# A change to a kernel

A Trainium2 kernel in raw Bass. Each change is traced through the code before it is run; then its result is given, and at the end why.

## The inputs

From the reference program:

~~~python
kernel_name = 'mk_conv_seq_d2_conv_nchw128_r2_e094ff'
~~~

The reference program's inputs, by name, type and shape:

~~~text
x: float32 [32, 64, 56, 56]
L0_conv_w1: float32 [64, 64, 3, 3]
L0_conv_gamma1: float32 [64]
L0_conv_beta1: float32 [64]
L0_conv_w2: float32 [64, 64, 3, 3]
L0_conv_gamma2: float32 [64]
L0_conv_beta2: float32 [64]
L1_conv_a: float32 [64]
L1_conv_b: float32 [64]
L1_conv_alpha_table: float32 [32, 8]
L1_conv_mix: float32 [64, 8]
L1_conv_id_gain: float32 [64]
L1_conv_bias: float32 [64]
~~~

## The kernel

This version passes the check below. Parts that the changes do not touch are left out, as marked.

~~~python
from contextlib import ExitStack
import concourse.bass as bass
from concourse import mybir
F32 = mybir.dt.float32
F16 = mybir.dt.float16
BF16 = mybir.dt.bfloat16
I32 = mybir.dt.int32
U16 = mybir.dt.uint16
ALU = mybir.AluOpType
ACT = mybir.ActivationFunctionType
AX = mybir.AxisListType
N, C, H, W = 32, 64, 56, 56
P = 2 * C
PAIRS = N // 2
PX = H * W
HP, WP = H + 2, W + 2
TAPS = 9
ROWS = 7
TILE = ROWS * W
TILES = 4
BANDS = 2
BAND = H // BANDS
EARLY_TILES = 2
EARLY_ROWS = ((0, 15), (27, 43))
LATE_ROWS = ((15, 27), (43, H))
HB = BAND + 2
COUNTS = 2 * TILES
BANK = 512
EPS = 1e-5
SPLIT = 64.0
K = 32
R = 8
CHUNK = PX // 2
CHUNKS = 2 * PAIRS
SUB = CHUNK // 4
QUADS = 4
TABLES = 5
STEPS = 16
CENTRES = STEPS + 1
T_ABS, T_CUBE, T_SQ, T_LIN, T_VAL = range(TABLES)
SIGN_QUADS = (1, 2, 3)
VECTOR_QUADS = (0,)
GROUP = 32
BUFS = 4
COPIES = 256
SHIFT = 192.0
POINT = 2.0 ** 25
TOP = 33 * POINT - 128
WIDEN = 256.0
GAMMA1, BETA1, GAMMA2, BETA2, SP_A, SP_B, ID_GAIN, BIAS, N_PAR = range(9)
(BN1_S, BN1_B, BN2_S, BN2_B, U_S, U_B, U_FLOOR, U_LO, U_HI, NEG_B2, AMP, INV_AMP, CELL_B,
 N_CST) = range(14)
def wait_past(eng, sem, count):
    if not isinstance(count, int) or count > 0:
        eng.wait_ge(sem, count)
# ... lines 56 to 60 left out
def convolutions(nc, sem, keep, wts, par_dram, mix_t, alpha_t, x, y1, y2):
    with ExitStack() as ctx:
        def sb(name, shape, dt=F32):
            return ctx.enter_context(nc.sbuf_tensor(name, shape, dt))
        xin = [sb(f"xin{b}", [P, PX]) for b in range(2)]
        split = [[sb(f"split{b}{part}", [P, HP * WP], F16) for part in range(2)] for b in range(2)]
        band_split = [[sb(f"band_split{b}{part}", [P, 2 * HB * WP], F16) for part in range(2)] for b in range(2)]
        halo = [sb(f"halo{b}", [P, 2 * W]) for b in range(2)]
        yout = [sb(f"yout{b}", [P, PX]) for b in range(2)]
        stats = sb("stats", [P, PAIRS * COUNTS, 6])
        mv = sb("mv", [P, 2])
        mean2 = sb("mean2", [P, 2])
        tmp = sb("tmp", [P, 8])
        raw = [sb(f"w_raw{n}", [P, TAPS * C]) for n in range(2)]
        below = [sb(f"w_below{n}", [P, TAPS * C]) for n in range(2)]
# ... lines 76 to 92 left out
        dhi = sb("dhi", [P, 2, TABLES, QUADS])
        dlo = sb("dlo", [P, 2, TABLES, QUADS])
        acc = ctx.enter_context(nc.psum_tensor("acc", [P, 2 * TILES, BANK], F32))
        ps_small = acc[:, 2 * TILES - 1, TILE:BANK]
        par, cst, avg, thr = keep["par"], keep["cst"], keep["avg"], keep["thr"]
        w_loaded = [sem(f"w_loaded{n}") for n in range(2)]
        small_loaded = sem("small_loaded")
# ... lines 100 to 103 left out
        early_hi = sem("early_hi_done")
        early_lo = sem("early_lo_done")
        halo_hi = sem("halo_hi_done")
        halo_lo = sem("halo_lo_done")
        w_chain = sem("w_chain")
        w_ready = sem("first_weights_ready")
        second_weights_ready = sem("second_weights_ready")
# ... lines 111 to 114 left out
        tile_begun = sem("tile_begun")
        steps_ready = sem("steps_ready")
        chain = sem("table_chain")
        borders_clear = sem("borders_clear")
        band_borders_clear = sem("band_borders_clear")
        normed = sem("normed")
        hi_done = sem("hi_done")
        lo_done = sem("lo_done")
        tile_done = sem("tile_done")
        evacuated = sem("evacuated")
        counted = sem("counted")
        tail = sem("bn_chain")
        stats_ready = sem("stats_ready")
        mean_ready = sem("mean_ready")
        var_ready = sem("var_ready")
        root_ready = sem("root_ready")
        bn_ready = sem("bn_ready")
        spline_ready = sem("spline_constants_ready")
# ... lines 133 to 135 left out
        def inner(t, first, end):
            return t[:, :].rearrange("p (h w) -> p h w", h=HP)[:, 1 + first:1 + end, 1:W + 1]
        def rows(t, first, end):
            return t[:, :].rearrange("p (h w) -> p h w", h=H)[:, first:end, :]
        def pieces(g, conv):
            if isinstance(g, int) and g == 0:
                return [(True, first, end) for first, end in EARLY_ROWS] + [(False, first, end) for first, end in LATE_ROWS]
            return [(False, 0, H)]
        def late(g):
            return g + 2
        def lo_late(g, conv):
            return g + 2 if conv == 0 else PAIRS + 1 + 2 * (g - PAIRS + 1)
        def bands(t):
            return t[:, :].rearrange("p (r h w) -> p r h w", r=2, h=HB)
        def band_inner(t):
            return bands(t)[:, :, 1:1 + BAND, 1:W + 1]
        def halo_row(t, band):
            own = slice(band * C, (band + 1) * C)
            row = HB - 1 if band == 0 else 0
            return bands(t)[own, :, row, 1:W + 1]
        def halo_of(t, band):
            return t[band * C:(band + 1) * C, :].rearrange("p (r w) -> p r w", r=2)
# ... lines 158 to 163 left out
        def is_last(n):
            return n in (half_rounds - 1, 2 * half_rounds - 1)
        @block.sync
        def _(sp):
            for first, end in EARLY_ROWS:
                sp.dma_start(xin[0][:, first * W:end * W], x[0][:, first * W:end * W]).then_inc(early_loaded, 16)
            for half in range(2):
                sp.dma_start(raw[0][half * C:(half + 1) * C, :], wts[0]).then_inc(w_loaded[0], 16)
            for first, end in LATE_ROWS:
                sp.dma_start(xin[0][:, first * W:end * W], x[0][:, first * W:end * W]).then_inc(late_loaded, 16)
            sp.dma_start(xin[1][:, :], x[1]).then_inc(loaded[1], 16)
            for half in range(2):
                sp.dma_start(raw[1][half * C:(half + 1) * C, :], wts[1]).then_inc(w_loaded[1], 16)
                sp.dma_start(par[half * C:(half + 1) * C, :], par_dram).then_inc(small_loaded, 16)
                sp.dma_start(mix_sb[:, half * C:(half + 1) * C], mix_t).then_inc(small_loaded, 16)
# ... lines 179 to 224 left out
        def _(pool):
            done = [0]
            def link(ins):
                done[0] += 1
                ins.then_inc(pool_chain, 1)
                pool.wait_ge(pool_chain, done[0])
            link(pool.memset(avg[:, :], 0.0))
            for base in (0, -C, C):
                link(pool.affine_select(out=avg[:, :], in_=avg[:, :], compare_op=ALU.not_equal, fill=0.5,
                                        base=base, pattern=[[-1, P]], channel_multiplier=1))
            pool.memset(tmp[:, 7:8], 0.0).then_inc(averaging_ready, 1)
            link(pool.memset(ident4[:, :], 0.0))
            for g in range(4):
                link(pool.affine_select(out=ident4[:, :], in_=ident4[:, :], compare_op=ALU.not_equal, fill=1.0,
                                        base=-g * GROUP, pattern=[[-1, GROUP]], channel_multiplier=1))
            link(pool.memset(cst[:, CELL_B:CELL_B + 1], SHIFT - 0.5 + 2.0 ** -10))
            for q in range(QUADS):
                for g in range(4):
                    above = SHIFT + 1 + 2 * (4 * q + g)
                    link(pool.memset(thr[g * GROUP:(g + 1) * GROUP, q:q + 1],
                                     0.5 - above if q in SIGN_QUADS else above))
                    link(pool.memset(keep["above"][g * GROUP:(g + 1) * GROUP, q:q + 1], above))
            pool.wait_ge(w_loaded[1], 32)
            link(pool.tensor_scalar(below[1][:, :], raw[1][:, :], 0.0, None, ALU.is_lt))
            link(pool.tensor_scalar(signs[1][:, :], raw[1][:, :], 0.0, None, ALU.is_gt))
            link(pool.tensor_tensor(signs[1][:, :], signs[1][:, :], below[1][:, :], ALU.subtract))
            pool.wait_ge(w_chain, 2)
            for part in range(2):
                pool.tensor_scalar(keep["w"][1][part][:, :], signs[1][:, :], row_scale[:, part:part + 1],
                                   None, ALU.mult).then_inc(second_weights_ready, 1)
            pool.wait_ge(steps_ready, 1)
            for t in range(TABLES):
                for half in range(2):
                    for q in range(QUADS):
                        for part, d in enumerate((dhi, dlo)):
                            link(pool.tensor_scalar(keep["diag"][part][:, half, t, q, :], ident4[:, :],
                                                    d[:, half, t, q:q + 1], None, ALU.mult))
        @block.scalar
        def _(act):
            def hi_parts(g, b, i, conv):
                if not (isinstance(g, int) and g < 2):
                    act.wait_ge(tile_done, TILES * (g - 1))
                if conv == 1:
                    act.wait_ge(loaded[b], 16 * (half_rounds - 1 + b) + 48 * (i - half_rounds + 1))
                    normed_so_far = 2 * (g - PAIRS)
                    for t in (xin[b], halo[b]):
                        act.activation(t[:, :], t[:, :], ACT.Relu, bias=cst[:, BN1_B:BN1_B + 1],
                                       scale=cst[:, BN1_S:BN1_S + 1]).then_inc(normed, 1)
                    act.wait_ge(normed, normed_so_far + 2)
                    for band in range(BANDS):
                        act.activation(halo_row(band_split[b][0], band), halo_of(halo[b], band),
                                       ACT.Identity, scale=1.0 / SPLIT).then_inc(halo_hi, 1)
                    act.activation(band_inner(band_split[b][0]),
                                   xin[b][:, :].rearrange("p (r h w) -> p r h w", r=2, h=BAND),
                                   ACT.Identity, scale=1.0 / SPLIT).then_inc(hi_done, 1)
                    return
                for early, first, end in pieces(g, conv):
                    if early:
                        act.wait_ge(early_loaded, 32)
                    elif isinstance(g, int) and g == 0:
                        act.wait_ge(late_loaded, 32)
                    else:
                        act.wait_ge(loaded[b], 16 * i + 16 * b)
                    act.activation(inner(split[b][0], first, end), rows(xin[b], first, end),
                                   ACT.Identity, scale=1.0 / SPLIT).then_inc(early_hi if early else hi_done, 1)
            def evacuate(g, b, i, conv):
                wait_past(act, stored[b], 16 * i)
                wait_past(act, counted, COUNTS * (g - 1))
                for part in range(2):
                    act.wait_ge(tile_done, TILES * g + 2 * part + 2)
                    act.activation(yout[b][:, :].rearrange("p (r k x) -> p k r x", r=2, k=TILES)[:, 2 * part:2 * part + 2],
                                   acc[:, 4 * part:4 * part + 4, 0:TILE].rearrange("p (k r) x -> p k r x", r=2),
                                   ACT.Copy).then_inc(evacuated, 1)
            def convolve(conv):
                start = conv * half_rounds
                hi_parts(2 * start, 0, start, conv)
                def body(i, n):
                    hi_parts(2 * i + 1, 1, i, conv)
                    evacuate(2 * i, 0, i, conv)
                    if not is_last(n):
                        hi_parts(2 * i + 2, 0, i + 1, conv)
                    evacuate(2 * i + 1, 1, i, conv)
                rounds(act, conv, body)
                act.wait_ge(var_ready, conv + 1)
                act.activation(tmp[:, 2:3], tmp[:, 1:2], ACT.Sqrt).then_inc(root_ready, 1)
                act.wait_ge(bn_ready, conv + 1)
                if conv == 1:
                    act.wait_ge(spline_ready, 2)
            act.wait_ge(w_chain, 1)
            act.activation(tmp[:, 5:6], row_scale[:, 0:1], ACT.Identity)
            convolve(0)
            convolve(1)
        @block.vector
        def _(dve):
            count = {w_chain: 0, chain: 0, tail: 0}
            def link(ins, of):
                count[of] += 1
                ins.then_inc(of, 1)
                dve.wait_ge(of, count[of])
            for part, scale in enumerate((SPLIT, 1.0)):
                link(dve.memset(row_scale[:, part:part + 1], scale), w_chain)
            for t in (*split[0], *split[1]):
                image = t[:, :].rearrange("p (h w) -> p h w", h=HP)
                dve.memset(image[:, 0:HP:HP - 1, :], 0.0).then_inc(borders_clear, 1)
                dve.memset(image[:, 1:H + 1, 0:WP:WP - 1], 0.0).then_inc(borders_clear, 1)
            def clear_bands():
                for t in (*band_split[0], *band_split[1]):
                    for r in range(2):
                        image = bands(t)[:, r]
                        dve.memset(image[0:C, 0:1, 1:W + 1], 0.0).then_inc(band_borders_clear, 1)
                        dve.memset(image[C:P, HB - 1:HB, 1:W + 1], 0.0).then_inc(band_borders_clear, 1)
                        dve.memset(image[:, :, 0:WP:WP - 1], 0.0).then_inc(band_borders_clear, 1)
            dve.wait_ge(w_loaded[0], 32)
            link(dve.tensor_scalar(below[0][:, :], raw[0][:, :], 0.0, None, ALU.is_lt), w_chain)
            link(dve.scalar_tensor_tensor(out=signs[0][:, :], in0=raw[0][:, :], scalar=0.0, in1=below[0][:, :],
# ... lines 340 to 343 left out
            def lo_parts(g, b, conv):
                if conv == 1:
                    for band in range(BANDS):
                        dve.wait_ge(halo_hi, 2 * (g - PAIRS) + band + 1)
                        dve.scalar_tensor_tensor(out=halo_row(band_split[b][1], band),
                                                 in0=halo_row(band_split[b][0], band), scalar=-SPLIT,
                                                 in1=halo_of(halo[b], band), op0=ALU.mult,
                                                 op1=ALU.add).then_inc(halo_lo, 1)
                    dve.wait_ge(hi_done, late(g))
                    for r in range(2):
                        image = xin[b][:, r * CHUNK:(r + 1) * CHUNK].rearrange("p (h w) -> p h w", h=BAND)
                        dve.scalar_tensor_tensor(out=band_inner(band_split[b][1])[:, r],
                                                 in0=band_inner(band_split[b][0])[:, r], scalar=-SPLIT, in1=image,
                                                 op0=ALU.mult, op1=ALU.add).then_inc(lo_done, 1)
                    return
                for early, first, end in pieces(g, conv):
                    if early:
                        dve.wait_ge(early_hi, 1 + EARLY_ROWS.index((first, end)))
                    elif (first, end) in LATE_ROWS:
                        dve.wait_ge(hi_done, late(g) - 1 + LATE_ROWS.index((first, end)))
                    else:
                        dve.wait_ge(hi_done, late(g))
                    dve.scalar_tensor_tensor(out=inner(split[b][1], first, end), in0=inner(split[b][0], first, end),
                                             scalar=-SPLIT, in1=rows(xin[b], first, end), op0=ALU.mult,
                                             op1=ALU.add).then_inc(early_lo if early else lo_done, 1)
            def take_stats(g, b, base):
                for t in range(COUNTS):
                    part, r, k = t // 4, t // 2 % 2, t // 4 * 2 + t % 2
                    dve.wait_ge(evacuated, 2 * g + 1 + part)
                    own = slice((r * TILES + k) * TILE, (r * TILES + k + 1) * TILE)
                    dve.bn_stats(stats[:, bass.ds(COUNTS * (g - base) + t, 1), :], yout[b][:, own]).then_inc(counted, 1)
            def copy_table():
                dve.wait_ge(table_ready, 1)
                dve.tensor_copy(ctl[:, :, 2:K + 2],
                                ps_small[:, 0:3 * K].rearrange("p (l k) -> p l k", l=3)).then_inc(table_copied, 1)
            def normalised_tables():
                def col(c):
                    return cst[:, c:c + 1]
# ... lines 382 to 421 left out
                link(dve.tensor_tensor(keep["first"][:, :], keep["plain"][:, :], halves[:, :], ALU.add), chain)
# ... lines 423 to 431 left out
                def col(c):
                    return cst[:, c:c + 1]
# ... lines 434 to 444 left out
            def spline_constants():
                def col(c):
                    return cst[:, c:c + 1]
                t = tmp[:, 6:7]
                dve.wait_ge(bn_ready, 2)
                link(dve.tensor_scalar(col(NEG_B2), col(BN2_B), -1.0, None, ALU.mult), tail)
                link(dve.tensor_tensor(t, col(U_S), col(BN2_B), ALU.mult), tail)
                link(dve.tensor_tensor(col(U_B), t, col(U_FLOOR), ALU.add), tail)
                link(dve.tensor_tensor(t, par[:, ID_GAIN:ID_GAIN + 1], col(BN2_B), ALU.mult), tail)
                link(dve.tensor_tensor(t, t, par[:, BIAS:BIAS + 1], ALU.add), tail)
                link(dve.tensor_tensor(t, t, col(INV_AMP), ALU.mult), tail)
                for name in ("first", "plain"):
                    first = keep[name][:, T_VAL:T_VAL + 1]
                    dve.tensor_tensor(first, first, t, ALU.add).then_inc(spline_ready, 1)
                dve.wait_ge(spline_ready, 2)
            def norm(conv, s, gamma):
                dve.wait_ge(counted, (conv + 1) * PAIRS * COUNTS)
                dve.bn_aggr(mv[:, :], stats[:, :, :]).then_inc(stats_ready, 1)
                dve.wait_ge(mean_ready, conv + 1)
                link(dve.tensor_copy(mean2[:, :], ps_small[:, 96:98]), tail)
                link(dve.tensor_tensor(tmp[:, 0:1], mv[:, 0:1], mean2[:, 0:1], ALU.subtract), tail)
                link(dve.tensor_tensor(tmp[:, 0:1], tmp[:, 0:1], tmp[:, 0:1], ALU.mult), tail)
                link(dve.tensor_scalar(tmp[:, 0:1], tmp[:, 0:1], EPS, None, ALU.add), tail)
                dve.tensor_tensor(tmp[:, 1:2], tmp[:, 0:1], mean2[:, 1:2], ALU.add).then_inc(var_ready, 1)
                dve.wait_ge(root_ready, conv + 1)
                root, r, t = tmp[:, 2:3], tmp[:, 3:4], tmp[:, 4:5]
                link(dve.reciprocal(r, root), tail)
                link(dve.tensor_tensor(t, r, r, ALU.mult), tail)
                link(dve.tensor_tensor(t, t, tmp[:, 1:2], ALU.mult), tail)
                link(dve.tensor_scalar(t, t, -0.5, 1.5, ALU.mult, ALU.add), tail)
                link(dve.tensor_tensor(r, r, t, ALU.mult), tail)
                scale, bias = cst[:, s:s + 1], cst[:, s + 1:s + 2]
                link(dve.tensor_tensor(scale, r, par[:, gamma:gamma + 1], ALU.mult), tail)
                link(dve.tensor_tensor(t, mean2[:, 0:1], scale, ALU.mult), tail)
                dve.tensor_tensor(bias, par[:, gamma + 1:gamma + 2], t, ALU.subtract).then_inc(bn_ready, 1)
            for conv, (s, gamma) in enumerate(((BN1_S, GAMMA1), (BN2_S, GAMMA2))):
                base = conv * PAIRS
                lo_parts(base, 0, conv)
                def body(i, n):
                    lo_parts(2 * i + 1, 1, conv)
                    take_stats(2 * i, 0, base)
                    if n == half_rounds:
                        steps()
                    if n == 0:
                        copy_table()
                        normalised_tables()
                        clear_bands()
                    if not is_last(n):
                        lo_parts(2 * i + 2, 0, conv)
                    take_stats(2 * i + 1, 1, base)
                    if n == 0:
                        coefficients()
                    if n == half_rounds:
                        position_constants()
# ... lines 499 to 502 left out
        def _(pe):
            def spline_tables():
                pe.wait_ge(small_loaded, 13 * 16)
                pe.wait_ge(evacuated, 2)
                for l, mix in enumerate((mix_sb[:, :], mix_by_group[:, 0, :], mix_by_group[:, 1, :])):
                    mm = pe.matmul(ps_small[:, l * K:(l + 1) * K], mix, alpha_sb[:, :], start=True, stop=True)
                mm.then_inc(table_ready, 1)
            def conv_pair(g, b, weights, conv):
                apart = len(pieces(g, conv)) > 1
                if apart:
                    pe.wait_ge(early_lo, 2)
                else:
                    if conv == 1:
                        pe.wait_ge(halo_lo, 2 * (g - PAIRS) + 2)
                    pe.wait_ge(lo_done, lo_late(g, conv))
                with_tables = isinstance(g, int) and g == 1
                for k in range(TILES):
                    if apart and k == EARLY_TILES:
                        pe.wait_ge(lo_done, lo_late(g, conv))
                    if with_tables and k == 1:
                        spline_tables()
                    if with_tables and k == TILES - 1:
                        pe.wait_ge(table_copied, 1)
                    wait_past(pe, evacuated, 2 * (g - 1) + 1 + (k >= 2))
                    pe.sem_inc(tile_begun, 1)
                    for tap in range(TAPS):
                        dy, dx = divmod(tap, 3)
                        for part in range(2):
                            for r in range(2):
                                own = slice(r * C, (r + 1) * C)
                                for h in range(2):
                                    if conv == 0:
                                        first = h * BAND + k * ROWS + dy
                                        image = split[b][part][:, :].rearrange("p (h w) -> p h w", h=HP)
                                    else:
                                        first = k * ROWS + dy
                                        image = bands(band_split[b][part])[:, h]
                                    mm = pe.matmul(acc[h * C:(h + 1) * C, 2 * k + r, 0:TILE],
                                                   weights[part][own, tap * C:(tap + 1) * C],
                                                   image[own, first:first + ROWS, dx:dx + W],
                                                   start=(tap == 0 and part == 0),
                                                   stop=(tap == TAPS - 1 and part == 1))
                    mm.then_inc(tile_done, 1)
            pe.wait_ge(w_ready, 2)
            pe.wait_ge(borders_clear, 8)
            for conv in range(2):
                def body(i, n):
                    for b in range(2):
                        conv_pair(2 * i + b, b, keep["w"][conv], conv)
                rounds(pe, conv, body)
                pe.wait_ge(stats_ready, conv + 1)
                if conv == 0:
                    pe.wait_ge(band_borders_clear, 24)
                    pe.wait_ge(averaging_ready, 1)
                    pe.wait_ge(second_weights_ready, 2)
                pe.matmul(ps_small[:, 96:98], avg[:, :], mv[:, :], start=True, stop=True).then_inc(mean_ready, 1)
def spline(nc, sem, keep, y2, x, out):
    with ExitStack() as ctx:
        def sb(name, shape, dt=F32):
            return ctx.enter_context(nc.sbuf_tensor(name, shape, dt))
# ... lines 563 to 569 left out
        tab = [ctx.enter_context(nc.psum_tensor(f"tab{s}", [P, 4, BANK], F32)) for s in range(2)]
        cst, par, thr, first = keep["cst"], keep["par"], keep["thr"], keep["first"]
# ... lines 572 to 612 left out
        def _(sp):
            def part(t, i, b):
                return in_front(sp, t[2 * i + b // 2][:, (b % 2) * CHUNK:(b % 2 + 1) * CHUNK])
            def load(i, b):
                c = BUFS * i + b
                ysrc = part(y2, i, b)
                xsrc = part(x, i, b)
                before, free = in_front(sp, c - 1), in_front(sp, 16 * (i + b // BUFS))
                wait_past(sp, offset_ready, before)
                wait_past(sp, cell_ready, before)
                sp.dma_start(place[b % 2][:, :], ysrc).then_inc(y_loaded[b % 2], 16)
                wait_past(sp, stored[b % BUFS], free)
                sp.dma_start(lin[b % BUFS][:, :], xsrc).then_inc(x_loaded[b % BUFS], 16)
            def spread(i, b):
                c = BUFS * i + b
                made, used = in_front(sp, c + 1), in_front(sp, vector_masks(c - 2))
                used_signs = in_front(sp, sign_masks(c - 2))
                sp.wait_ge(cell_ready, made)
                wait_past(sp, mask_ready, used)
                wait_past(sp, sign_mask_ready, used_signs)
                first_two = isinstance(c, int) and c < 2
                for g in range(2 if first_two else 4):
                    for j in range(4):
                        sp.dma_start(cell4[b % 2][g * GROUP:(g + 1) * GROUP, j, :],
                                     cell[b % 2][j * GROUP:(j + 1) * GROUP, :]).then_inc(copied[b % 2], 16)
            def store(i, b):
                dst = part(out, i, b)
                made = in_front(sp, BUFS * i + b + 1)
                sp.wait_ge(whole, made)
                sp.dma_start(dst, lin[b % BUFS][:, :]).then_inc(stored[b % BUFS], 16)
            spread(0, 0)
            load(0, 2)
            spread(0, 1)
            def body(i, b, n):
                if exists(n, b - 1):
                    store(i, b - 1)
                if exists(n, b + 3):
                    load(i, b + 3)
                if exists(n, b + 2):
                    spread(i, b + 2)
            rounds(sp, body)
            store(CHUNKS // BUFS - 1, BUFS - 1)
            for b in range(BUFS):
                sp.wait_ge(stored[b], 16 * (CHUNKS // BUFS))
        @block.scalar
        def _(act):
            def position(i, b):
                act.wait_ge(sum_ready, BUFS * i + b + 1)
                act.activation(place[b % 2][:, :], lin[b % BUFS][:, :], ACT.Identity, bias=cc(U_B),
                               scale=cc(U_S)).then_inc(place_ready, 1)
            def cells(i, b):
                act.wait_ge(fixed_ready, BUFS * i + b + 1)
                wait_past(act, copied[b % 2], 256 * (2 * i + b // 2))
                upper = place[b % 2][:, :].bitcast(U16)[:, 1:2 * CHUNK:2]
                act.activation(cell[b % 2][:, :], upper, ACT.Identity, bias=cc(CELL_B),
                               scale=2.0 ** -9).then_inc(cell_ready, 1)
            def spread(i, b):
                act.wait_ge(cell_ready, BUFS * i + b + 1)
                for g in range(2, 4):
                    for j in range(4):
                        act.dma_start(cell4[b % 2][g * GROUP:(g + 1) * GROUP, j, :],
                                      cell[b % 2][j * GROUP:(j + 1) * GROUP, :]).then_inc(copied[b % 2], 16)
            def sides(i, b):
                c = BUFS * i + b
                act.wait_ge(offset_ready, c + 1)
                wait_past(act, cubes_ready, c)
                act.activation(side[:, :], offset[b % 2][:, :], ACT.Abs, scale=1 / POINT).then_inc(side_ready, 1)
            def sign_mask(i, b, q):
                act.wait_ge(copied[b % 2], 256 * (2 * i + b // 2 + 1))
                wait_past(act, table_ready, TABLES * (BUFS * i + b - 1))
                act.activation(mask[b % 2][q][:, :, :], cell4[b % 2][:, :, :], ACT.Sign,
                               bias=thr[:, q:q + 1]).then_inc(sign_mask_ready, 1)
            position(0, 0)
            cells(0, 0)
            spread(0, 0)
            position(0, 1)
            cells(0, 1)
            spread(0, 1)
            sides(0, 0)
            def body(i, b, n):
                following, after = exists(n, b + 1), exists(n, b + 2)
                if after:
                    position(i, b + 2)
                if following:
                    sign_mask(i, b + 1, SIGN_QUADS[0])
                if after:
                    cells(i, b + 2)
                if following:
                    sign_mask(i, b + 1, SIGN_QUADS[1])
                    sign_mask(i, b + 1, SIGN_QUADS[2])
                    sides(i, b + 1)
            rounds(act, body)
# ... lines 705 to 806 left out
        def _(pe):
            def table(i, b, t):
                c = BUFS * i + b
                wait_past(pe, table_used, TABLES * c + t - 1)
                for q in range(QUADS):
                    if t == 0 and isinstance(c, int) and c == 0:
                        pe.wait_ge(mask_ready, q + 1)
                    elif t == 0 and q in SIGN_QUADS:
                        pe.wait_ge(sign_mask_ready, sign_masks(c - 1) + SIGN_QUADS.index(q) + 1)
                    elif t == 0:
                        pe.wait_ge(mask_ready, vector_masks(c - 1) + VECTOR_QUADS.index(q) + 1)
                    for sub in range(4):
                        for part in range(2):
                            for j in range(4):
                                mm = pe.matmul(tab[(b + t) % 2][j * GROUP:(j + 1) * GROUP, sub, 0:SUB],
                                               keep["diag"][part][:, j % 2, t, q, :],
                                               mask[b % 2][q][:, j, sub * SUB:(sub + 1) * SUB],
                                               start=(q == 0 and part == 0),
                                               stop=(q == QUADS - 1 and part == 1))
                mm.then_inc(table_ready, 1)
            def body(i, b, n):
                for t in range(TABLES):
                    table(i, b, t)
            for i in range(CHUNKS // BUFS):
                for b in range(BUFS):
                    body(i, b, i)
def build(nc, x, w1, w2, par_dram, mix_t, alpha_t, out):
    y1 = nc.dram_tensor("y1_scratch", (PAIRS, P, PX), F32).ap()
    y2 = nc.dram_tensor("y2_scratch", (PAIRS, P, PX), F32).ap()
    x_pairs = x.rearrange("(j a) c h w -> j (a c) (h w)", a=2)
    out_pairs = out.rearrange("(j a) c h w -> j (a c) (h w)", a=2)
    with ExitStack() as ctx:
        def sb(name, shape, dt=F32):
            return ctx.enter_context(nc.sbuf_tensor(name, shape, dt))
        def sem(name):
            return ctx.enter_context(nc.semaphore(name))
        keep = {
            "par": sb("par_sb", [P, N_PAR]),
            "cst": sb("cst", [P, N_CST]),
            "avg": sb("avg", [P, P]),
            "thr": sb("thr", [P, QUADS]),
            "first": sb("first", [P, TABLES]),
# ... lines 849 to 859 left out
def kernel(x, L0_conv_w1, L0_conv_gamma1, L0_conv_beta1, L0_conv_w2, L0_conv_gamma2, L0_conv_beta2,
# ... lines 861 to 874 left out
    args = [nc.dram_tensor("in_" + name, a.shape, F32, kind="ExternalInput").ap() for name, a in arrays.items()]
    out = nc.dram_tensor("out", (N, C, H, W), F32, kind="ExternalOutput").ap()
# ... lines 877 to 880 left out
~~~

## The check

Each version is built for the chip and then run in the instruction-level simulator with its race detector on. The run must end, and the outputs must be finite and agree with the reference within bounds. A version can fail by a data race, a semaphore race, a deadlock, NaN or inf, wrong values, a read of memory that it has not written, or a refusal by the build. The simulator fills memory that was never written with NaN and refuses most reads of bytes that still belong to an earlier tile. The race detector takes semaphore waits and drains, with what follows from them, as order. Queue order serves between TensorE's matmuls and transposes, except in the row-tile case below; on another engine it does not order a compute instruction's write after an earlier compute instruction's read, whatever the distance. It also counts as data races, when nothing orders them, two engines on one PSUM bank and 32-partition quadrant, reads included; two matmuls from different row tiles of one tiling mode into one bank and quadrant; and two Pool instructions in which different Q7 cores both read or both write the same 16 partitions, the cores being counted from each operand's start partition. A wait on an engine's compute instruction covers its earlier compute instructions. Most reads of SBUF or PSUM bytes last written under another tensor's name are refused, padding included.

## Change 1, to the kernel above

~~~diff
--- before.py
+++ after.py
@@ -23,6 +23,7 @@
 EARLY_TILES = 2
 EARLY_ROWS = ((0, 15), (27, 43))
 LATE_ROWS = ((15, 27), (43, H))
+BAND_PIECES = ((0, 15), (15, BAND))
 HB = BAND + 2
 COUNTS = 2 * TILES
 BANK = 512
@@ -69,6 +70,10 @@
         yout = [sb(f"yout{b}", [P, PX]) for b in range(2)]
         stats = sb("stats", [P, PAIRS * COUNTS, 6])
         mv = sb("mv", [P, 2])
+        most = sb("mean_var_of_most", [P, 2])
+        most_scaled = sb("scaled_mean_var_of_most", [P, 2])
+        rest = sb("mean_var_of_rest", [P, 2])
+        apart2 = sb("between", [P, 2])
         mean2 = sb("mean2", [P, 2])
         tmp = sb("tmp", [P, 8])
         raw = [sb(f"w_raw{n}", [P, TAPS * C]) for n in range(2)]
@@ -93,6 +98,7 @@
         dhi = sb("dhi", [P, 2, TABLES, QUADS])
         dlo = sb("dlo", [P, 2, TABLES, QUADS])
         acc = ctx.enter_context(nc.psum_tensor("acc", [P, 2 * TILES, BANK], F32))
+        ps_mean = acc[:, 0, TILE:TILE + 2]
         ps_small = acc[:, 2 * TILES - 1, TILE:BANK]
         par, cst, avg, thr = keep["par"], keep["cst"], keep["avg"], keep["thr"]
         w_loaded = [sem(f"w_loaded{n}") for n in range(2)]
@@ -118,6 +124,8 @@
         borders_clear = sem("borders_clear")
         band_borders_clear = sem("band_borders_clear")
         normed = sem("normed")
+        band_early_hi = sem("early_band_hi_done")
+        band_early_lo = sem("early_band_lo_done")
         hi_done = sem("hi_done")
         lo_done = sem("lo_done")
         tile_done = sem("tile_done")
@@ -141,6 +149,8 @@
             if isinstance(g, int) and g == 0:
                 return [(True, first, end) for first, end in EARLY_ROWS] + [(False, first, end) for first, end in LATE_ROWS]
             return [(False, 0, H)]
+        def split_up(g, conv):
+            return isinstance(g, int) and g == conv * PAIRS
         def late(g):
             return g + 2
         def lo_late(g, conv):
@@ -167,8 +177,6 @@
         def _(sp):
             for first, end in EARLY_ROWS:
                 sp.dma_start(xin[0][:, first * W:end * W], x[0][:, first * W:end * W]).then_inc(early_loaded, 16)
-            for half in range(2):
-                sp.dma_start(raw[0][half * C:(half + 1) * C, :], wts[0]).then_inc(w_loaded[0], 16)
             for first, end in LATE_ROWS:
                 sp.dma_start(xin[0][:, first * W:end * W], x[0][:, first * W:end * W]).then_inc(late_loaded, 16)
             sp.dma_start(xin[1][:, :], x[1]).then_inc(loaded[1], 16)
@@ -244,6 +252,17 @@
                     link(pool.memset(thr[g * GROUP:(g + 1) * GROUP, q:q + 1],
                                      0.5 - above if q in SIGN_QUADS else above))
                     link(pool.memset(keep["above"][g * GROUP:(g + 1) * GROUP, q:q + 1], above))
+            cleared = [0]
+            def clear(region):
+                cleared[0] += 1
+                pool.memset(region, 0.0).then_inc(band_borders_clear, 1)
+                pool.wait_ge(band_borders_clear, cleared[0])
+            for t in (*band_split[0], *band_split[1]):
+                for r in range(2):
+                    image = bands(t)[:, r]
+                    clear(image[0:C, 0:1, 1:W + 1])
+                    clear(image[C:P, HB - 1:HB, 1:W + 1])
+                    clear(image[:, :, 0:WP:WP - 1])
             pool.wait_ge(w_loaded[1], 32)
             link(pool.tensor_scalar(below[1][:, :], raw[1][:, :], 0.0, None, ALU.is_lt))
             link(pool.tensor_scalar(signs[1][:, :], raw[1][:, :], 0.0, None, ALU.is_gt))
@@ -259,14 +278,33 @@
                         for part, d in enumerate((dhi, dlo)):
                             link(pool.tensor_scalar(keep["diag"][part][:, half, t, q, :], ident4[:, :],
                                                     d[:, half, t, q:q + 1], None, ALU.mult))
+        def x_bands(b, first, end):
+            return xin[b][:, :].rearrange("p (r h w) -> p r h w", r=2, h=BAND)[:, :, first:end]
+        def split_bands(b, part, first, end):
+            return band_inner(band_split[b][part])[:, :, first:end]
         @block.scalar
         def _(act):
+            def first_bands(b):
+                for early, (first, end) in zip((True, False), BAND_PIECES):
+                    for t in (x_bands(b, first, end), halo[b][:, :]) if early else (x_bands(b, first, end),):
+                        act.activation(t, t, ACT.Relu, bias=cst[:, BN1_B:BN1_B + 1],
+                                       scale=cst[:, BN1_S:BN1_S + 1]).then_inc(normed, 1)
+                    act.wait_ge(normed, 2 if early else 3)
+                    if early:
+                        for band in range(BANDS):
+                            act.activation(halo_row(band_split[b][0], band), halo_of(halo[b], band),
+                                           ACT.Identity, scale=1.0 / SPLIT).then_inc(halo_hi, 1)
+                    act.activation(split_bands(b, 0, first, end), x_bands(b, first, end), ACT.Identity,
+                                   scale=1.0 / SPLIT).then_inc(band_early_hi if early else hi_done, 1)
             def hi_parts(g, b, i, conv):
                 if not (isinstance(g, int) and g < 2):
                     act.wait_ge(tile_done, TILES * (g - 1))
                 if conv == 1:
                     act.wait_ge(loaded[b], 16 * (half_rounds - 1 + b) + 48 * (i - half_rounds + 1))
-                    normed_so_far = 2 * (g - PAIRS)
+                    if split_up(g, conv):
+                        first_bands(b)
+                        return
+                    normed_so_far = 2 * (g - PAIRS) + 1
                     for t in (xin[b], halo[b]):
                         act.activation(t[:, :], t[:, :], ACT.Relu, bias=cst[:, BN1_B:BN1_B + 1],
                                        scale=cst[:, BN1_S:BN1_S + 1]).then_inc(normed, 1)
@@ -291,6 +329,8 @@
                 wait_past(act, stored[b], 16 * i)
                 wait_past(act, counted, COUNTS * (g - 1))
                 for part in range(2):
+                    if isinstance(g, int) and g % PAIRS == PAIRS - 1:
+                        act.wait_ge(counted, COUNTS * g + 4 * part + 4)
                     act.wait_ge(tile_done, TILES * g + 2 * part + 2)
                     act.activation(yout[b][:, :].rearrange("p (r k x) -> p k r x", r=2, k=TILES)[:, 2 * part:2 * part + 2],
                                    acc[:, 4 * part:4 * part + 4, 0:TILE].rearrange("p (k r) x -> p k r x", r=2),
@@ -310,6 +350,8 @@
                 act.wait_ge(bn_ready, conv + 1)
                 if conv == 1:
                     act.wait_ge(spline_ready, 2)
+            for half in range(2):
+                act.dma_start(raw[0][half * C:(half + 1) * C, :], wts[0]).then_inc(w_loaded[0], 16)
             act.wait_ge(w_chain, 1)
             act.activation(tmp[:, 5:6], row_scale[:, 0:1], ACT.Identity)
             convolve(0)
@@ -327,13 +369,6 @@
                 image = t[:, :].rearrange("p (h w) -> p h w", h=HP)
                 dve.memset(image[:, 0:HP:HP - 1, :], 0.0).then_inc(borders_clear, 1)
                 dve.memset(image[:, 1:H + 1, 0:WP:WP - 1], 0.0).then_inc(borders_clear, 1)
-            def clear_bands():
-                for t in (*band_split[0], *band_split[1]):
-                    for r in range(2):
-                        image = bands(t)[:, r]
-                        dve.memset(image[0:C, 0:1, 1:W + 1], 0.0).then_inc(band_borders_clear, 1)
-                        dve.memset(image[C:P, HB - 1:HB, 1:W + 1], 0.0).then_inc(band_borders_clear, 1)
-                        dve.memset(image[:, :, 0:WP:WP - 1], 0.0).then_inc(band_borders_clear, 1)
             dve.wait_ge(w_loaded[0], 32)
             link(dve.tensor_scalar(below[0][:, :], raw[0][:, :], 0.0, None, ALU.is_lt), w_chain)
             link(dve.scalar_tensor_tensor(out=signs[0][:, :], in0=raw[0][:, :], scalar=0.0, in1=below[0][:, :],
@@ -349,6 +384,15 @@
                                                  in0=halo_row(band_split[b][0], band), scalar=-SPLIT,
                                                  in1=halo_of(halo[b], band), op0=ALU.mult,
                                                  op1=ALU.add).then_inc(halo_lo, 1)
+                    if split_up(g, conv):
+                        for early, (first, end) in zip((True, False), BAND_PIECES):
+                            dve.wait_ge(band_early_hi if early else hi_done, 1 if early else late(g))
+                            for r in range(2):
+                                dve.scalar_tensor_tensor(out=split_bands(b, 1, first, end)[:, r],
+                                                         in0=split_bands(b, 0, first, end)[:, r], scalar=-SPLIT,
+                                                         in1=x_bands(b, first, end)[:, r], op0=ALU.mult,
+                                                         op1=ALU.add).then_inc(band_early_lo if early else lo_done, 1)
+                        return
                     dve.wait_ge(hi_done, late(g))
                     for r in range(2):
                         image = xin[b][:, r * CHUNK:(r + 1) * CHUNK].rearrange("p (h w) -> p h w", h=BAND)
@@ -366,6 +410,16 @@
                     dve.scalar_tensor_tensor(out=inner(split[b][1], first, end), in0=inner(split[b][0], first, end),
                                              scalar=-SPLIT, in1=rows(xin[b], first, end), op0=ALU.mult,
                                              op1=ALU.add).then_inc(early_lo if early else lo_done, 1)
+            def take_last_stats(g, base):
+                for t in range(COUNTS):
+                    k, r = divmod(t, 2)
+                    dve.wait_ge(tile_done, TILES * g + k + 1)
+                    dve.bn_stats(stats[:, COUNTS * (g - base) + t, :], acc[:, 2 * k + r, 0:TILE]).then_inc(counted, 1)
+            def most_of_stats(conv):
+                dve.wait_ge(counted, (conv * PAIRS + PAIRS - 1) * COUNTS)
+                link(dve.bn_aggr(most[:, :], stats[:, 0:(PAIRS - 1) * COUNTS, :]), tail)
+                link(dve.tensor_scalar(most_scaled[:, :], most[:, :], 1 - 1 / PAIRS, None, ALU.mult), tail)
+                link(dve.tensor_scalar(most_scaled[:, 1:2], most_scaled[:, 1:2], EPS, None, ALU.add), tail)
             def take_stats(g, b, base):
                 for t in range(COUNTS):
                     part, r, k = t // 4, t // 2 % 2, t // 4 * 2 + t % 2
@@ -447,36 +501,44 @@
                     return cst[:, c:c + 1]
                 t = tmp[:, 6:7]
                 dve.wait_ge(bn_ready, 2)
+                link(dve.scalar_tensor_tensor(out=col(U_B), in0=col(U_S), scalar=col(BN2_B), in1=col(U_FLOOR),
+                                              op0=ALU.mult, op1=ALU.add), tail)
                 link(dve.tensor_scalar(col(NEG_B2), col(BN2_B), -1.0, None, ALU.mult), tail)
-                link(dve.tensor_tensor(t, col(U_S), col(BN2_B), ALU.mult), tail)
-                link(dve.tensor_tensor(col(U_B), t, col(U_FLOOR), ALU.add), tail)
-                link(dve.tensor_tensor(t, par[:, ID_GAIN:ID_GAIN + 1], col(BN2_B), ALU.mult), tail)
-                link(dve.tensor_tensor(t, t, par[:, BIAS:BIAS + 1], ALU.add), tail)
-                link(dve.tensor_tensor(t, t, col(INV_AMP), ALU.mult), tail)
+                link(dve.scalar_tensor_tensor(out=t, in0=par[:, ID_GAIN:ID_GAIN + 1], scalar=col(BN2_B),
+                                              in1=par[:, BIAS:BIAS + 1], op0=ALU.mult, op1=ALU.add), tail)
                 for name in ("first", "plain"):
                     first = keep[name][:, T_VAL:T_VAL + 1]
-                    dve.tensor_tensor(first, first, t, ALU.add).then_inc(spline_ready, 1)
+                    dve.scalar_tensor_tensor(out=first, in0=t, scalar=col(INV_AMP), in1=first, op0=ALU.mult,
+                                             op1=ALU.add).then_inc(spline_ready, 1)
                 dve.wait_ge(spline_ready, 2)
             def norm(conv, s, gamma):
                 dve.wait_ge(counted, (conv + 1) * PAIRS * COUNTS)
-                dve.bn_aggr(mv[:, :], stats[:, :, :]).then_inc(stats_ready, 1)
+                link(dve.bn_aggr(rest[:, :], stats[:, (PAIRS - 1) * COUNTS:PAIRS * COUNTS, :]), tail)
+                gap, square = apart2[:, 0:1], apart2[:, 1:2]
+                link(dve.tensor_tensor(gap, rest[:, 0:1], most[:, 0:1], ALU.subtract), tail)
+                link(dve.scalar_tensor_tensor(out=mv[:, :], in0=rest[:, :], scalar=1 / PAIRS, in1=most_scaled[:, :],
+                                              op0=ALU.mult, op1=ALU.add), tail)
+                link(dve.scalar_tensor_tensor(out=square, in0=gap, scalar=(PAIRS - 1) / PAIRS ** 2, in1=gap,
+                                              op0=ALU.mult, op1=ALU.mult), tail)
+                dve.tensor_tensor(mv[:, 1:2], mv[:, 1:2], square, ALU.add).then_inc(stats_ready, 1)
                 dve.wait_ge(mean_ready, conv + 1)
-                link(dve.tensor_copy(mean2[:, :], ps_small[:, 96:98]), tail)
-                link(dve.tensor_tensor(tmp[:, 0:1], mv[:, 0:1], mean2[:, 0:1], ALU.subtract), tail)
-                link(dve.tensor_tensor(tmp[:, 0:1], tmp[:, 0:1], tmp[:, 0:1], ALU.mult), tail)
-                link(dve.tensor_scalar(tmp[:, 0:1], tmp[:, 0:1], EPS, None, ALU.add), tail)
-                dve.tensor_tensor(tmp[:, 1:2], tmp[:, 0:1], mean2[:, 1:2], ALU.add).then_inc(var_ready, 1)
+                dve.wait_ge(stats_ready, conv + 1)
+                var, minus_mean = tmp[:, 1:2], mean2[:, 0:1]
+                link(dve.tensor_tensor(tmp[:, 0:1], mv[:, 0:1], ps_mean[:, 0:1], ALU.subtract), tail)
+                dve.scalar_tensor_tensor(out=var, in0=tmp[:, 0:1], scalar=tmp[:, 0:1], in1=ps_mean[:, 1:2],
+                                         op0=ALU.mult, op1=ALU.add).then_inc(var_ready, 1)
+                link(dve.tensor_scalar(minus_mean, ps_mean[:, 0:1], -1.0, None, ALU.mult), tail)
                 dve.wait_ge(root_ready, conv + 1)
+                dve.wait_ge(var_ready, conv + 1)
                 root, r, t = tmp[:, 2:3], tmp[:, 3:4], tmp[:, 4:5]
                 link(dve.reciprocal(r, root), tail)
-                link(dve.tensor_tensor(t, r, r, ALU.mult), tail)
-                link(dve.tensor_tensor(t, t, tmp[:, 1:2], ALU.mult), tail)
+                link(dve.scalar_tensor_tensor(out=t, in0=r, scalar=var, in1=r, op0=ALU.mult, op1=ALU.mult), tail)
                 link(dve.tensor_scalar(t, t, -0.5, 1.5, ALU.mult, ALU.add), tail)
-                link(dve.tensor_tensor(r, r, t, ALU.mult), tail)
                 scale, bias = cst[:, s:s + 1], cst[:, s + 1:s + 2]
-                link(dve.tensor_tensor(scale, r, par[:, gamma:gamma + 1], ALU.mult), tail)
-                link(dve.tensor_tensor(t, mean2[:, 0:1], scale, ALU.mult), tail)
-                dve.tensor_tensor(bias, par[:, gamma + 1:gamma + 2], t, ALU.subtract).then_inc(bn_ready, 1)
+                link(dve.scalar_tensor_tensor(out=scale, in0=r, scalar=t, in1=par[:, gamma:gamma + 1],
+                                              op0=ALU.mult, op1=ALU.mult), tail)
+                dve.scalar_tensor_tensor(out=bias, in0=minus_mean, scalar=scale, in1=par[:, gamma + 1:gamma + 2],
+                                         op0=ALU.mult, op1=ALU.add).then_inc(bn_ready, 1)
             for conv, (s, gamma) in enumerate(((BN1_S, GAMMA1), (BN2_S, GAMMA2))):
                 base = conv * PAIRS
                 lo_parts(base, 0, conv)
@@ -488,10 +550,13 @@
                     if n == 0:
                         copy_table()
                         normalised_tables()
-                        clear_bands()
                     if not is_last(n):
                         lo_parts(2 * i + 2, 0, conv)
-                    take_stats(2 * i + 1, 1, base)
+                    if is_last(n):
+                        most_of_stats(conv)
+                        take_last_stats(2 * i + 1, base)
+                    else:
+                        take_stats(2 * i + 1, 1, base)
                     if n == 0:
                         coefficients()
                     if n == half_rounds:
@@ -507,43 +572,65 @@
                 for l, mix in enumerate((mix_sb[:, :], mix_by_group[:, 0, :], mix_by_group[:, 1, :])):
                     mm = pe.matmul(ps_small[:, l * K:(l + 1) * K], mix, alpha_sb[:, :], start=True, stop=True)
                 mm.then_inc(table_ready, 1)
-            def conv_pair(g, b, weights, conv):
-                apart = len(pieces(g, conv)) > 1
-                if apart:
+            def taps(b, weights, conv, k, parts):
+                for tap in range(TAPS):
+                    dy, dx = divmod(tap, 3)
+                    for part in parts:
+                        for r in range(2):
+                            own = slice(r * C, (r + 1) * C)
+                            for h in range(2):
+                                if conv == 0:
+                                    first = h * BAND + k * ROWS + dy
+                                    image = split[b][part][:, :].rearrange("p (h w) -> p h w", h=HP)
+                                else:
+                                    first = k * ROWS + dy
+                                    image = bands(band_split[b][part])[:, h]
+                                mm = pe.matmul(acc[h * C:(h + 1) * C, 2 * k + r, 0:TILE],
+                                               weights[part][own, tap * C:(tap + 1) * C],
+                                               image[own, first:first + ROWS, dx:dx + W],
+                                               start=(tap == 0 and part == 0),
+                                               stop=(tap == TAPS - 1 and part == 1))
+                return mm
+            def opening_pair(g, b, weights, conv):
+                if conv == 0:
+                    pe.wait_ge(w_ready, 1)
+                    pe.wait_ge(early_hi, 2)
+                else:
+                    pe.wait_ge(halo_hi, 2)
+                    pe.wait_ge(band_early_hi, 1)
+                for k in range(EARLY_TILES):
+                    wait_past(pe, evacuated, 2 * (g - 1) + 1)
+                    pe.sem_inc(tile_begun, 1)
+                    taps(b, weights, conv, k, (0,))
+                if conv == 0:
+                    pe.wait_ge(w_ready, 2)
                     pe.wait_ge(early_lo, 2)
                 else:
-                    if conv == 1:
-                        pe.wait_ge(halo_lo, 2 * (g - PAIRS) + 2)
-                    pe.wait_ge(lo_done, lo_late(g, conv))
+                    pe.wait_ge(halo_lo, 2)
+                    pe.wait_ge(band_early_lo, 2)
+                for k in range(EARLY_TILES):
+                    taps(b, weights, conv, k, (1,)).then_inc(tile_done, 1)
+                pe.wait_ge(lo_done, lo_late(g, conv))
+                for k in range(EARLY_TILES, TILES):
+                    wait_past(pe, evacuated, 2 * (g - 1) + 2)
+                    pe.sem_inc(tile_begun, 1)
+                    taps(b, weights, conv, k, range(2)).then_inc(tile_done, 1)
+            def conv_pair(g, b, weights, conv):
+                if split_up(g, conv):
+                    opening_pair(g, b, weights, conv)
+                    return
+                if conv == 1:
+                    pe.wait_ge(halo_lo, 2 * (g - PAIRS) + 2)
+                pe.wait_ge(lo_done, lo_late(g, conv))
                 with_tables = isinstance(g, int) and g == 1
                 for k in range(TILES):
-                    if apart and k == EARLY_TILES:
-                        pe.wait_ge(lo_done, lo_late(g, conv))
                     if with_tables and k == 1:
                         spline_tables()
                     if with_tables and k == TILES - 1:
                         pe.wait_ge(table_copied, 1)
                     wait_past(pe, evacuated, 2 * (g - 1) + 1 + (k >= 2))
                     pe.sem_inc(tile_begun, 1)
-                    for tap in range(TAPS):
-                        dy, dx = divmod(tap, 3)
-                        for part in range(2):
-                            for r in range(2):
-                                own = slice(r * C, (r + 1) * C)
-                                for h in range(2):
-                                    if conv == 0:
-                                        first = h * BAND + k * ROWS + dy
-                                        image = split[b][part][:, :].rearrange("p (h w) -> p h w", h=HP)
-                                    else:
-                                        first = k * ROWS + dy
-                                        image = bands(band_split[b][part])[:, h]
-                                    mm = pe.matmul(acc[h * C:(h + 1) * C, 2 * k + r, 0:TILE],
-                                                   weights[part][own, tap * C:(tap + 1) * C],
-                                                   image[own, first:first + ROWS, dx:dx + W],
-                                                   start=(tap == 0 and part == 0),
-                                                   stop=(tap == TAPS - 1 and part == 1))
-                    mm.then_inc(tile_done, 1)
-            pe.wait_ge(w_ready, 2)
+                    taps(b, weights, conv, k, range(2)).then_inc(tile_done, 1)
             pe.wait_ge(borders_clear, 8)
             for conv in range(2):
                 def body(i, n):
@@ -555,7 +642,8 @@
                     pe.wait_ge(band_borders_clear, 24)
                     pe.wait_ge(averaging_ready, 1)
                     pe.wait_ge(second_weights_ready, 2)
-                pe.matmul(ps_small[:, 96:98], avg[:, :], mv[:, :], start=True, stop=True).then_inc(mean_ready, 1)
+                pe.wait_ge(evacuated, 2 * (conv + 1) * PAIRS - 1)
+                pe.matmul(ps_mean, avg[:, :], mv[:, :], start=True, stop=True).then_inc(mean_ready, 1)
 def spline(nc, sem, keep, y2, x, out):
     with ExitStack() as ctx:
         def sb(name, shape, dt=F32):
~~~

### Trace

1. Hunks in order.
 - `BAND_PIECES` splits a 28-row band at row 15.
 - Four new [P,2] SBUF tensors are added: `most`, `most_scaled`, `rest`, `apart2`.
 - `ps_mean` is bank 0, columns 392:394. It replaces bank 7's `ps_small[:, 96:98]`.
 - Semaphores `band_early_hi` and `band_early_lo` are new. `split_up` is true at g=0 and g=16.
 - The `raw[0]` loads move from SP to ACT, and the band border clears move from DVE to Pool.
 - ACT gains `first_bands`, a new `normed_so_far` offset, and a `counted` wait in the last evacuations.
 - DVE gains a split `lo_parts`, `take_last_stats` and `most_of_stats`. `norm` and `spline_constants` are rewritten.
 - PE gains `taps` and `opening_pair`. The mean matmul waits on `evacuated`.

2. The four new tensors hold 32 bytes of data per partition, so no sum is needed. Each new tensor has a writer before its reader: `most` and `most_scaled` in `most_of_stats`, `rest`, then `gap` and `square` in `norm`.

3. Weights load. Both ACT DMAs add 16 to `w_loaded[0]`, and DVE waits for 32, the full count of both. ACT may issue plain DMAs. PE now waits `w_ready` 1 before part 0 and 2 before part 1. The producing lines are partly left out; the old wait was for 2 in all.

4. Borders. Four tensors × two images × three clears make 24, the value PE awaits before conv 1. Could two Pool clears conflict across Q7 cores, with starts at partitions 0 and 64? `pool.wait_ge(band_borders_clear, cleared[0])` follows every clear, so each is complete before the next. ACT and DVE write columns 1:57 of rows 1..28, plus row 29 on partitions 0:64 and row 0 on 64:128. The clears take row 0 on 0:64, row 29 on 64:128 and columns 0 and 57, so the bytes are disjoint.

5. ACT counts. At g=16, `first_bands` raises `normed` to 2 (early rows and halo), waits 2, then to 3, and waits 3. At g=17 the offset is 2·1+1=3, and after two more the wait is 5. At g=31 it is 31+2=33, matching 3+2·15. `halo_hi` reaches 2 at g=16, so g=17 awaits 3 and 4. `hi_done` stands at 17 after g=15. The late piece makes it 18, which is `late(16)`.

6. DVE counts. `lo_done` is 17 after g=15. The late piece of g=16 adds two, giving 19, and `lo_late(16,1)` is 17+2·1=19. The early piece gives `band_early_lo` 2, which PE awaits. While DVE reads early rows 0..14 of `xin[0]`, ACT rewrites rows 15..27 in place. These are distinct bytes in both images.

7. Do the opening matmuls read unfinished rows? In conv 1, k=1, dy=2 reads padded rows 9..15, and early rows 0..14 land in padded 1..15. Row 0 is a border or the halo, covered by `halo_hi` 2 and `band_borders_clear` 24. In conv 0, h=1 reaches 28+7+2+6=43, and source rows 27..42 fill padded 28..43. Late ACT writes begin at padded 16 and 44. Tiles 2 and 3 wait for `lo_done`, which follows `hi_done` through DVE. No unfinished row is read.

8. Split accumulation. Part 0 of tiles 0 and 1 opens banks 0..3, and part 1 follows without start. The zero region is one bank × the quadrants written, as the Trainium skill's PSUM page states. Each bank opens once per output half: r picks bank 2k+r and h picks partitions 0:64 or 64:128. Thus no start clears another open sum, and row tiles r=0 and r=1 use different banks. `tile_done` rises only after part 1, two for tiles 0 and 1, which evacuation part 0 awaits.

9. Last pair, g=15. DVE reads banks 2k and 2k+1 after `tile_done` 60+k+1, while PE is in later banks. Could ACT evacuation collide with those reads? Part 0 waits `counted` 120+4=124, so statistics for banks 0..3 are done and DVE has only 4..7 left. Part 1 waits 128. At g=31 the values are 252 and 256. DVE needs only tiles, and tile 0 of g=15 needs `evacuated` 29 from pair 14, so no cycle forms. ACT evacuating pair 14 part 1 touches banks 4..7; tile 2 waits for 30.
 The body of `rounds` is left out. That i is an int in the last and opening rounds is not printed.

10. Mean matmul in bank 0. `evacuated` ≥ 31 means ACT has read banks 0..3 of pair 15; for conv 1 it is 63. `stats_ready` follows all bn_stats. ACT's part 1 is in banks 4..7, so no bank is shared. Does conv 1 tile 0 write bank 0 before DVE has read `ps_mean`? PE awaits `band_early_hi`; ACT produced that after `bn_ready`, which comes after all three PSUM reads of `norm`. Tiles 2 and 3 await 32, so the opening is ordered.

11. Norm dependencies. The combined mean is most·15/16 + rest/16. The variance adds gap²·15/256, the exact between-group term. EPS is added once, in `most_scaled[:, 1:2]`, and survives the 0.5+0.5 average. `most_of_stats` waits 120 and 248; `norm` waits 128 and 256. Each step is linked; `mv` waits `stats_ready`, and `tmp[:, 1:2]` waits `var_ready` and `root_ready`. `stats` is rewritten in conv 1 after both linked bn_aggr. `mean2` is last read by the `bn_ready` instruction, which later waited DVE instructions cover. Each DVE instruction has at most one PSUM tensor input.

12. Formulas. t = r·var·r, then 1.5−0.5t, scale = r·t·gamma, and bias = −mean·scale+beta; all equal the old ones. `U_B` = U_S·B2+U_FLOOR. The table constant becomes (gain·B2+bias)·INV_AMP added to `first` and `plain`. `t` is linked before both readers, and `spline_ready` still ends at 2.

13. Left-out lines: SP's waits for reloading `xin` and any consumer of `tile_begun` are not printed. The totals of `lo_done`, `halo_lo`, `hi_done` and `tile_begun` per pair stay as before, and the early pieces precede the late ones on each engine.

14. No fault was found. The riskiest new access is the mean matmul into bank 0 beside the last evacuation, closed by `pe.wait_ge(evacuated, 2 * (conv + 1) * PAIRS - 1)`. The direct bn_stats reads are closed by the ACT wait `COUNTS * g + 4 * part + 4`. The expectation is that the version passes.

Verdict before the run: it passes the check (chance of passing: 84 in 100).

### Result

The version passed the check.

## Why change 1 passed

A near version failed with a data race:

~~~text
PsumBankConflict: PSUM bank conflict (core 0): PE WRITE(acc) and the earlier Activation READ(acc) both use PSUM bank 7, partitions 0-31, and nothing orders them: the earlier instruction is Activation instruction #54 and engine PE is only synchronized with Activation instructions through #52.
Prior Instruction I-663 : ACT Activation wait:S[tile_done]>=64 out=[dt.float32@yout1_set+784:[[3136, 128], [392, 2], [1568, 2], [1, 392]]] in=[dt.float32@acc_set+2048:[[4096, 128], [512, 4], [1, 392]], 0, 1, 0] func=ActivationFunctionType.Copy  update:S[evacuated]++1
[cut]
~~~

From that version to this one:

~~~diff
--- before.py
+++ after.py
@@ -99,4 +99,5 @@
         dlo = sb("dlo", [P, 2, TABLES, QUADS])
         acc = ctx.enter_context(nc.psum_tensor("acc", [P, 2 * TILES, BANK], F32))
+        ps_mean = acc[:, 0, TILE:TILE + 2]
         ps_small = acc[:, 2 * TILES - 1, TILE:BANK]
         par, cst, avg, thr = keep["par"], keep["cst"], keep["avg"], keep["thr"]
@@ -524,8 +525,8 @@
                 dve.wait_ge(stats_ready, conv + 1)
                 var, minus_mean = tmp[:, 1:2], mean2[:, 0:1]
-                link(dve.tensor_tensor(tmp[:, 0:1], mv[:, 0:1], ps_small[:, 96:97], ALU.subtract), tail)
-                dve.scalar_tensor_tensor(out=var, in0=tmp[:, 0:1], scalar=tmp[:, 0:1], in1=ps_small[:, 97:98],
+                link(dve.tensor_tensor(tmp[:, 0:1], mv[:, 0:1], ps_mean[:, 0:1], ALU.subtract), tail)
+                dve.scalar_tensor_tensor(out=var, in0=tmp[:, 0:1], scalar=tmp[:, 0:1], in1=ps_mean[:, 1:2],
                                          op0=ALU.mult, op1=ALU.add).then_inc(var_ready, 1)
-                link(dve.tensor_scalar(minus_mean, ps_small[:, 96:97], -1.0, None, ALU.mult), tail)
+                link(dve.tensor_scalar(minus_mean, ps_mean[:, 0:1], -1.0, None, ALU.mult), tail)
                 dve.wait_ge(root_ready, conv + 1)
                 dve.wait_ge(var_ready, conv + 1)
@@ -642,5 +643,6 @@
                     pe.wait_ge(averaging_ready, 1)
                     pe.wait_ge(second_weights_ready, 2)
-                pe.matmul(ps_small[:, 96:98], avg[:, :], mv[:, :], start=True, stop=True).then_inc(mean_ready, 1)
+                pe.wait_ge(evacuated, 2 * (conv + 1) * PAIRS - 1)
+                pe.matmul(ps_mean, avg[:, :], mv[:, :], start=True, stop=True).then_inc(mean_ready, 1)
 def spline(nc, sem, keep, y2, x, out):
     with ExitStack() as ctx:
~~~

The place most easily broken is the one-column-pair mean matmul beside the last evacuation. Before change 1, `take_stats` waited `dve.wait_ge(evacuated, 2 * g + 1 + part)`, so `stats_ready` implied that all 32 evacuations of conv 0 were complete. `take_last_stats` reads `acc` directly after `tile_done`, and that implied order is gone: `stats_ready` no longer says anything about ACT's final part 1.

The near version wrote the mean to `ps_small[:, 96:98]`, in bank 7, with no wait on `evacuated`. The message names PE's write and Activation #54, whose `tile_done>=64` and offset 2048 mark it as part 1 of g=15, reading banks 4 to 7; PE was synchronized only through #52. In this version `ps_mean` lies in bank 0, and `pe.wait_ge(evacuated, 2 * (conv + 1) * PAIRS - 1)` gives 31 and 63, so part 0, which reads banks 0 to 3, is complete. Part 1 may still run, but in other banks.

The deciding rule is that two engines on one bank and quadrant need an order, even at disjoint columns. The message and the Trainium skill's page on PSUM both give it. Conv 1 cannot write `ps_mean`'s bank early: PE waits `band_early_hi`, which ACT raises after `bn_ready`. Bank 0 without the new wait was not run.

On a chip. No chip run of this version is shown, and a pass in the simulator leaves that open.

The trace in hindsight. The forecast was right. Step 10 decided it: evacuation counts 31 and 63 cover the readers of banks 0 to 3, and part 1 stays in banks 4 to 7. Step 9 closed the companion risk, ACT against the direct `bn_stats` reads, with counts 124 and 128, then 252 and 256. Step 10 did not say that the old `take_stats` wait had carried this order before. Steps 3, 9 and 13 leaned in part on left-out lines: the `w_ready` producers, `rounds`, and SP's reloads. The pass settles these doubts for the simulator only.

To carry over. When statistics begin to read PSUM directly instead of the evacuated copy, check which later PSUM writes relied on the old chain through the evacuation, and compare them by bank and quadrant, not by column.
